# Per-level hand-off of the decayed attention score blocks from the tensor engine to the vector engine, with the first gate-projection matmul issued earlier

A Trainium2 kernel in raw Bass, reviewed for correctness before it was run.

## The reference

~~~python
import numpy as np
import jax
import jax.numpy as jnp
def _softmax(x, axis=-1):
    return jax.nn.softmax(x, axis=axis)
def _gelu(x):
    return jax.nn.gelu(x, approximate=True)
def _silu(x):
    return jax.nn.silu(x)
def _sigmoid(x):
    return jax.nn.sigmoid(x)
def _layernorm(x, axis=-1, eps=1e-05):
    m = jnp.mean(x, axis=axis, keepdims=True)
    v = jnp.var(x, axis=axis, keepdims=True)
    return (x - m) / jnp.sqrt(v + eps)
def _scatter_add(tgt, idx, src, axis=0):
    return tgt.at[idx].add(src)
def _segment_sum(src, seg, n):
    return jax.ops.segment_sum(src, seg, n)
kernel_name = 'mk_perceiver_d1_seqx_r4_1ae3d5'
def setup_inputs(seed: int=0):
    np.random.seed(seed)
    _w = jnp.asarray
    def _rec_inputs():
        import jax
        import jax.numpy as jnp
        _rk = jax.random.key(seed)
        x = -0.0002928 + 1 * jax.random.normal(jax.random.fold_in(_rk, 1), (2, 64, 256), jnp.float32)
        _lenS = 64 - jax.random.randint(jax.random.fold_in(_rk, 7), (2,), 0, max(1, 64 // 4) + 1, jnp.int32)
        _lenS2 = 1024 - jax.random.randint(jax.random.fold_in(_rk, 8), (2,), 0, max(1, 1024 // 4) + 1, jnp.int32)
        _ctx_1024P = jax.random.normal(jax.random.fold_in(_rk, 11), (2, 16, 256), jnp.float32)
        _ctx_1024c = jax.random.dirichlet(jax.random.fold_in(_rk, 511), 0.3 * jnp.ones((16,), jnp.float32), (2, 1024))
        _ctx_1024t = jnp.einsum('bsk,bkd->bsd', _ctx_1024c, _ctx_1024P)
        _ctx_1024t = _ctx_1024t * jax.lax.rsqrt(jnp.mean(jnp.square(_ctx_1024t)) + 1e-12) * 0.953939
        ctx_1024 = -1.39393e-06 + 0.999914 * (_ctx_1024t + 0.3 * jax.random.normal(jax.random.fold_in(_rk, 611), (2, 1024, 256), jnp.float32))
        return (x, ctx_1024)
    x, ctx_1024 = _rec_inputs()
    def _L0_xattn_setup():
        import jax, jax.numpy as jnp
        import numpy as np
        B, NQ, NK, D = (2, 512, 512, 256)
        HEADS, DIM_HEAD = (16, 64)
        INNER = HEADS * DIM_HEAD
        DIM_OUT = 256
        key = jax.random.key(seed)
        ks = jax.random.split(key, 8)
        s = lambda fan_in: 1.0 / np.sqrt(fan_in)
        return {'x': jax.random.normal(ks[0], (B, NQ, D), jnp.float32), 'context': jax.random.normal(ks[1], (B, NK, D), jnp.float32), 'Wq': jax.random.normal(ks[2], (D, INNER), jnp.float32) * s(D), 'Wkv': jax.random.normal(ks[3], (D, 2 * INNER), jnp.float32) * s(D), 'null_key': jax.random.normal(ks[4], (DIM_HEAD,), jnp.float32), 'null_value': jax.random.normal(ks[5], (DIM_HEAD,), jnp.float32), 'Wout': jax.random.normal(ks[6], (INNER, DIM_OUT), jnp.float32) * s(INNER), 'bout': jnp.zeros((DIM_OUT,), jnp.float32)}
    _L0_xattn_all = _L0_xattn_setup()
    _L0_xattn_in = {k: v for k, v in _L0_xattn_all.items() if k in ('Wq', 'Wkv', 'null_key', 'null_value', 'Wout', 'bout')}
    del _L0_xattn_all
    def _L0_attn_setup():
        import jax, jax.numpy as jnp
        import numpy as np
        HEADS = 4
        EPS = 1e-05
        GATE_LOGIT_NORMALIZER = 16.0
        B, N, D = (4, 512, 256)
        DK, DV, R = (256, 512, 16)
        def _gla_scan(q, k, v, gk):
            dk, dv = (q.shape[1], v.shape[1])
            def step(S, inp):
                q_t, k_t, v_t, g_t = inp
                S = S * jnp.exp(g_t)[:, None] + k_t[:, None] * v_t[None, :]
                return (S, q_t @ S)
            S0 = jnp.zeros((dk, dv), q.dtype)
            _, o = jax.lax.scan(step, S0, (q, k, v, gk))
            return o
        key = jax.random.key(seed)
        ks = jax.random.split(key, 10)
        s = 0.02
        return {'x': jax.random.normal(ks[0], (B, N, D), jnp.float32), 'Wq': jax.random.normal(ks[1], (D, DK), jnp.float32) * s, 'Wk': jax.random.normal(ks[2], (D, DK), jnp.float32) * s, 'Wv': jax.random.normal(ks[3], (D, DV), jnp.float32) * s, 'Wg': jax.random.normal(ks[4], (D, DV), jnp.float32) * s, 'Wgk1': jax.random.normal(ks[5], (D, R), jnp.float32) * s, 'Wgk2': jax.random.normal(ks[6], (R, DK), jnp.float32) * s, 'bgk2': jnp.zeros((DK,), jnp.float32), 'Wo': jax.random.normal(ks[7], (DV, D), jnp.float32) * s, 'g_norm_weight': jnp.ones((DV // HEADS,), jnp.float32)}
    _L0_attn_all = _L0_attn_setup()
    _L0_attn_in = {k: v for k, v in _L0_attn_all.items() if k in ('Wq', 'Wk', 'Wv', 'Wg', 'Wgk1', 'Wgk2', 'bgk2', 'Wo', 'g_norm_weight')}
    del _L0_attn_all
    def _L0_ffn_setup():
        import jax, jax.numpy as jnp
        import numpy as np
        TOP_K = 2
        CAP_FACTOR = 1.25
        EPS = 1.1920929e-07
        key = jax.random.key(seed)
        ks = jax.random.split(key, 6)
        B, S, D, E, H = (8, 512, 256, 8, 1024)
        return {'hidden_states': jax.random.normal(ks[0], (B, S, D), jnp.float32), 'wg': jax.random.normal(ks[1], (D, E), jnp.float32) * 0.02, 'fc1_w': jax.random.normal(ks[2], (E, H, D), jnp.float32) * 0.02, 'fc1_b': jnp.zeros((E, H), jnp.float32), 'fc2_w': jax.random.normal(ks[3], (E, H, D), jnp.float32) * 0.02, 'fc2_b': jnp.zeros((E, D), jnp.float32), 'ln_gamma': jnp.ones((D,), jnp.float32), 'ln_beta': jnp.zeros((D,), jnp.float32)}
    _L0_ffn_all = _L0_ffn_setup()
    _L0_ffn_in = {k: v for k, v in _L0_ffn_all.items() if k in ('wg', 'fc1_w', 'fc1_b', 'fc2_w', 'fc2_b', 'ln_gamma', 'ln_beta')}
    del _L0_ffn_all
    return {'x': x, 'ctx_1024': ctx_1024, 'L0_xattn_Wq': _L0_xattn_in['Wq'], 'L0_xattn_Wkv': _L0_xattn_in['Wkv'], 'L0_xattn_null_key': _L0_xattn_in['null_key'], 'L0_xattn_null_value': _L0_xattn_in['null_value'], 'L0_xattn_Wout': _L0_xattn_in['Wout'], 'L0_xattn_bout': _L0_xattn_in['bout'], 'L0_attn_Wq': _L0_attn_in['Wq'], 'L0_attn_Wk': _L0_attn_in['Wk'], 'L0_attn_Wv': _L0_attn_in['Wv'], 'L0_attn_Wg': _L0_attn_in['Wg'], 'L0_attn_Wgk1': _L0_attn_in['Wgk1'], 'L0_attn_Wgk2': _L0_attn_in['Wgk2'], 'L0_attn_bgk2': _L0_attn_in['bgk2'], 'L0_attn_Wo': _L0_attn_in['Wo'], 'L0_attn_g_norm_weight': _L0_attn_in['g_norm_weight'], 'L0_ffn_wg': _L0_ffn_in['wg'], 'L0_ffn_fc1_w': _L0_ffn_in['fc1_w'], 'L0_ffn_fc1_b': _L0_ffn_in['fc1_b'], 'L0_ffn_fc2_w': _L0_ffn_in['fc2_w'], 'L0_ffn_fc2_b': _L0_ffn_in['fc2_b'], 'L0_ffn_ln_gamma': _L0_ffn_in['ln_gamma'], 'L0_ffn_ln_beta': _L0_ffn_in['ln_beta']}
def reference(x, ctx_1024, L0_xattn_Wq, L0_xattn_Wkv, L0_xattn_null_key, L0_xattn_null_value, L0_xattn_Wout, L0_xattn_bout, L0_attn_Wq, L0_attn_Wk, L0_attn_Wv, L0_attn_Wg, L0_attn_Wgk1, L0_attn_Wgk2, L0_attn_bgk2, L0_attn_Wo, L0_attn_g_norm_weight, L0_ffn_wg, L0_ffn_fc1_w, L0_ffn_fc1_b, L0_ffn_fc2_w, L0_ffn_fc2_b, L0_ffn_ln_gamma, L0_ffn_ln_beta):
    import jax
    import jax.numpy as jnp
    def _L0_xattn_ref(x, context, Wq, Wkv, null_key, null_value, Wout, bout):
        import jax, jax.numpy as jnp
        import numpy as np
        B, NQ, NK, D = (2, 512, 512, 256)
        HEADS, DIM_HEAD = (16, 64)
        INNER = HEADS * DIM_HEAD
        DIM_OUT = 256
        b = x.shape[0]
        scale = DIM_HEAD ** (-0.5)
        q = x @ Wq
        kv = context @ Wkv
        k, v = jnp.split(kv, 2, axis=-1)
        split_heads = lambda t: t.reshape(t.shape[0], t.shape[1], HEADS, DIM_HEAD).transpose(0, 2, 1, 3)
        q, k, v = map(split_heads, (q, k, v))
        nk = jnp.broadcast_to(null_key, (b, HEADS, 1, DIM_HEAD))
        nv = jnp.broadcast_to(null_value, (b, HEADS, 1, DIM_HEAD))
        k = jnp.concatenate((nk, k), axis=-2)
        v = jnp.concatenate((nv, v), axis=-2)
        q = jnp.tanh(q)
        k = jnp.tanh(k)
        sim = jnp.einsum('bhid,bhjd->bhij', q, k) * scale
        attn = jax.nn.softmax(sim, axis=-1)
        out = jnp.einsum('bhij,bhjd->bhid', attn, v)
        out = out.transpose(0, 2, 1, 3).reshape(b, -1, INNER)
        return out @ Wout + bout
    def _L0_attn_ref(x, Wq, Wk, Wv, Wg, Wgk1, Wgk2, bgk2, Wo, g_norm_weight):
        import jax, jax.numpy as jnp
        import numpy as np
        HEADS = 4
        EPS = 1e-05
        GATE_LOGIT_NORMALIZER = 16.0
        B, N, D = (4, 512, 256)
        DK, DV, R = (256, 512, 16)
        def _gla_scan(q, k, v, gk):
            dk, dv = (q.shape[1], v.shape[1])
            def step(S, inp):
                q_t, k_t, v_t, g_t = inp
                S = S * jnp.exp(g_t)[:, None] + k_t[:, None] * v_t[None, :]
                return (S, q_t @ S)
            S0 = jnp.zeros((dk, dv), q.dtype)
            _, o = jax.lax.scan(step, S0, (q, k, v, gk))
            return o
        b, n, d = x.shape
        h = HEADS
        dk = Wq.shape[1] // h
        dv = Wv.shape[1] // h
        split = lambda t, hd: t.reshape(b, n, h, hd).transpose(0, 2, 1, 3)
        q = split(x @ Wq, dk) * dk ** (-0.5)
        k = split(x @ Wk, dk)
        v = split(x @ Wv, dv)
        gk = jax.nn.log_sigmoid(x @ Wgk1 @ Wgk2 + bgk2) / GATE_LOGIT_NORMALIZER
        gk = split(gk, dk)
        o = jax.vmap(jax.vmap(_gla_scan))(q, k, v, gk)
        o = o.transpose(0, 2, 1, 3)
        g = (x @ Wg).reshape(b, n, h, dv)
        o = o * jax.lax.rsqrt(jnp.mean(o * o, axis=-1, keepdims=True) + EPS) * g_norm_weight
        o = o * (g * jax.nn.sigmoid(g))
        return o.reshape(b, n, h * dv) @ Wo
    def _L0_ffn_ref(hidden_states, wg, fc1_w, fc1_b, fc2_w, fc2_b, ln_gamma, ln_beta):
        import jax, jax.numpy as jnp
        import numpy as np
        TOP_K = 2
        CAP_FACTOR = 1.25
        EPS = 1.1920929e-07
        B, S, D = hidden_states.shape
        E = wg.shape[1]
        N = B * S
        k = TOP_K
        C = k * int(CAP_FACTOR * ((N + E - 1) // E))
        x = hidden_states.reshape(N, D)
        scores = jax.nn.softmax(x @ wg, axis=-1)
        gates, idx = jax.lax.top_k(scores, k)
        gates = gates / jnp.clip(jnp.sum(gates, -1, keepdims=True), EPS)
        masks = jax.nn.one_hot(idx, E, dtype=jnp.int32)
        counts = masks.sum(0)
        offsets = jnp.concatenate([jnp.zeros((1, E), jnp.int32), jnp.cumsum(counts, 0)[:-1]], 0)
        loc = jnp.cumsum(masks, 0) - 1 + offsets[None]
        loc_sel = (loc * masks).sum(-1)
        keep = loc_sel < C
        gates = gates * keep.astype(gates.dtype)
        pos = jnp.where(keep, idx * C + loc_sel, E * C)
        xk = jnp.broadcast_to(x[:, None, :], (N, k, D)).reshape(N * k, D)
        buf = jnp.zeros((E * C + 1, D), x.dtype).at[pos.reshape(-1)].set(xk)
        disp = buf[:E * C].reshape(E, C, D)
        h = jax.nn.silu(jnp.einsum('ecd,ehd->ech', disp, fc1_w) + fc1_b[:, None, :])
        y = jnp.einsum('ech,ehd->ecd', h, fc2_w) + fc2_b[:, None, :]
        ybuf = jnp.concatenate([y.reshape(E * C, D), jnp.zeros((1, D), y.dtype)], 0)
        combined = jnp.sum(gates[..., None] * ybuf[pos], axis=1)
        res = hidden_states + combined.reshape(B, S, D)
        mu = jnp.mean(res, -1, keepdims=True)
        var = jnp.var(res, -1, keepdims=True)
        return (res - mu) * jax.lax.rsqrt(var + 1e-05) * ln_gamma + ln_beta
    x = x + _L0_xattn_ref(_layernorm(x, axis=-1), ctx_1024, L0_xattn_Wq, L0_xattn_Wkv, L0_xattn_null_key, L0_xattn_null_value, L0_xattn_Wout, L0_xattn_bout)
    x = x + _L0_attn_ref(_layernorm(x, axis=-1), L0_attn_Wq, L0_attn_Wk, L0_attn_Wv, L0_attn_Wg, L0_attn_Wgk1, L0_attn_Wgk2, L0_attn_bgk2, L0_attn_Wo, L0_attn_g_norm_weight)
    x = x + _L0_ffn_ref(_layernorm(x, axis=-1), L0_ffn_wg, L0_ffn_fc1_w, L0_ffn_fc1_b, L0_ffn_fc2_w, L0_ffn_fc2_b, L0_ffn_ln_gamma, L0_ffn_ln_beta)
    return x
_drawn_inputs = setup_inputs
def setup_inputs(seed=0):
    import zlib
    import numpy as np
    out = dict(_drawn_inputs(seed))
    spreads = {'L0_xattn_bout': (0.0, 0.1),
     'L0_attn_bgk2': (0.0, 2.0),
     'L0_attn_g_norm_weight': (1.0, 0.6),
     'L0_ffn_fc1_b': (0.0, 0.789),
     'L0_ffn_fc2_b': (0.0, 0.272),
     'L0_ffn_ln_gamma': (1.0, 0.2),
     'L0_ffn_ln_beta': (0.0, 0.1)}
    factors = {'L0_xattn_null_key': 64.0,
     'L0_xattn_null_value': 29.797,
     'L0_attn_Wgk1': 8.0,
     'L0_attn_Wgk2': 8.0}
    for name, (base, spread) in spreads.items():
        noise = np.random.default_rng([zlib.crc32(name.encode()), seed]).standard_normal(out[name].shape)
        drawn = base * np.exp(spread * noise) if base else spread * noise
        out[name] = jnp.asarray(drawn.astype(out[name].dtype))
    for name, factor in factors.items():
        out[name] = (out[name] * factor).astype(out[name].dtype)
    return out
~~~

## The kernel before

This version passed the check below.

Parts that the change does not touch are left out, as marked.

~~~python
from contextlib import ExitStack
import numpy as np
import concourse.bass as bass
from concourse import mybir
F32 = mybir.dt.float32
F32R = mybir.dt.float32r
BF16 = mybir.dt.bfloat16
F16 = mybir.dt.float16
U32 = mybir.dt.uint32
ALU = mybir.AluOpType
ACT = mybir.ActivationFunctionType
AX = mybir.AxisListType
P = 128
B, S, D = 2, 64, 256
NK = 1024
H, DH = 16, 64
INNER = H * DH
DC = D // P
CK = 256
NC = NK // CK
KT = CK // P
G = 2
HG = H // G
PG = HG // 2
NPAIR = H // 2
PK = PG // KT
LH, LDK, LDV, LR = 4, 64, 128, 16
UNIT = 1024.0
SCORE_SCALE = DH ** -0.5 / UNIT ** 2
LEVELS = [32, 16, 8, 4, 2, 1]
NL = len(LEVELS)
GATE_NORM = 16.0
E, FH = 8, 1024
FC = FH // P
N_TOK = B * S
EX = E + 4
CAP = 2 * int(1.25 * ((N_TOK + E - 1) // E))
SLOTS = 64
LN_EPS = 1e-5
GATE_EPS = 1.1920929e-07
assert B * S == P and CAP <= SLOTS
C_EYE, C_ONES, C_STRICT, C_IOTA8, C_FIRST, C_MASK, C_DECAY, C_SLOT = 0, 128, 256, 384, 392, 400, 784, 1552
C_WIDTH = C_SLOT + E * SLOTS
# ... lines 44 to 63 left out
def block_kernel(nc, a, out):
    with ExitStack() as whole:
        def sem(name):
            return whole.enter_context(nc.semaphore(name))
        def alloc(stack, name, shape, dt=F32):
            return stack.enter_context(nc.sbuf_tensor(name, shape, dt))
        ps = whole.enter_context(nc.psum_tensor("ps", [P, 8, 512], F32))
# ... lines 71 to 87 left out
        xn = keep("xn", [P, D])
        xnT = keep("xnT", [P, DC, P])
        bout = keep("bout", [P, D])
        gamma = keep("gamma", [P, D])
# ... lines 92 to 96 left out
        w_lv = keep("w_lv", [P, DC, LH * LDV])
        w_lg = keep("w_lg", [P, DC, LH * LDV])
        w_lo = keep("w_lo", [P, LH, D + EX])
        w_loT = keep("w_loT", [P, DC, LH * LDV])
# ... lines 101 to 121 left out
        NE = 4
# ... lines 123 to 153 left out
        gate_l = alloc(lin, "gate_l", [P, 2, P], F32R)
        spans = alloc(lin, "spans", [P, NL * P], F32R)
        loT = alloc(lin, "loT", [P, 4, P])
        sides = alloc(lin, "sides", [P, 2, NL, P])
        fused_room = sides[:].rearrange("p j l t -> p (j l t)")
        w_fused = fused_room[:, 0:DC * D].rearrange("p (c n) -> p c n", c=DC)
# ... lines 160 to 260 left out
        spans_ready = sem("spans_ready")
        sides_ready = sem("sides_ready")
        hT_zero = sem("hT_zero")
        logit_psum = sem("logit_psum")
# ... lines 265 to 275 left out
        own_psum = sem("own_psum")
        lev_psum = sem("lev_psum")
        att_ready = sem("att_ready")
        lo_psum = sem("lo_psum")
# ... lines 280 to 317 left out
        NU = len(units)
        STEPS = NU * KT
        AHEAD = KT + 1
        def mix_bank(half, g):
            return 2 * half + g
        K_BANK, S_BANK = 4, 6
        NULL_BANK = 5
        Q_BANK = (1, 0, 2, 3)
        SPREAD_BANK = (6, 7, 1, 0)
        Y_BANK = (2, 5)
# ... lines 328 to 337 left out
        def _(sp):
            def load_ctxT(n):
                if n >= 2:
                    if n == 2:
                        sp.wait_ge(first_ready, 1)
                    else:
                        sp.wait_ge(ctxT_ready, n - 2)
                sp.dma_start(stage_t[:, n % 2], a["ctxT"][n]).then_inc(ld_ctxT[n % 2], 16)
# ... lines 346 to 394 left out
            sp.dma_start(w_lv[:], chunked("lWv")).then_inc(ld_lin, 16)
            sp.dma_start(w_lg[:], chunked("lWg")).then_inc(ld_lin, 16)
            sp.dma_start(w_lo[:, :, 0:D], chunked("lWo")).then_inc(ld_lin, 16)
            sp.dma_start(w_loT[:], chunked("lWoT")).then_inc(ld_lin, 16)
# ... lines 399 to 424 left out
        def _(pool):
# ... lines 426 to 455 left out
            for n in range(3):
                if n == 0:
# ... lines 458 to 477 left out
                    nc.gpsimd.memset(w_rc[:, :, E:EX], -1.0 / D).then_inc(w_rc_ready, 1)
                    nc.gpsimd.tensor_copy(spans[:], const[:, C_DECAY:C_DECAY + NL * P]).then_inc(spans_ready, 1)
                if n == 2:
                    pool.wait_ge(rstd_ready, 3)
# ... lines 482 to 640 left out
        def _(dve):
            V = nc.vector
# ... lines 643 to 681 left out
            def add_to_sum(s):
# ... lines 683 to 685 left out
                if c == 0:
                    V.tensor_copy(total, src).then_inc(esum_ready, 1)
                else:
                    dve.wait_ge(esum_ready, s - 2 * G + 1)
                    V.tensor_tensor(total, total, src, ALU.add).then_inc(esum_ready, 1)
# ... lines 691 to 700 left out
            dve.wait_ge(xnT_psum, 1)
            V.tensor_copy(xnT[:], ps[:, 0, 0:DC * P].rearrange("p (c t) -> p c t", c=DC)).then_inc(xnT_ready, 1)
            split_wk(0)
            dve.wait_ge(ld_ctxT[0], 16)
# ... lines 705 to 720 left out
            for s in range(KT):
                low_exponentials(s)
                add_to_sum(s)
            for s in range(KT):
                low_keys(s + AHEAD)
            for u in range(1, NU):
                b, c, g = units[u]
                n = b * NC + c
                for s in range(KT * u, KT * (u + 1)):
                    low_exponentials(s)
                    add_to_sum(s)
                for kp in range(KT * u + AHEAD, min(KT * (u + 1) + AHEAD, STEPS)):
                    low_keys(kp)
                if u == NU - 2:
                    dve.wait_ge(ld_lin, 16 * 10)
                    link(V.tensor_reduce(gk_mean[0:LR, 0:1], w_gkT, AX.X, ALU.add))
                    link(V.tensor_scalar(gk_mean[0:LR, 1:2], gk_mean[0:LR, 0:1], 1.0 / D, None, ALU.mult))
                    V.tensor_scalar(w_gkT, w_gkT, gk_mean[0:LR, 1:2], None, ALU.subtract).then_inc(gk_centred, 1)
                if u == 4:
                    dve.wait_ge(nk_tanh, 1)
                    dve.wait_ge(null_zero, 1)
                    for r in range(2):
                        rows = slice(64 * r, 64 * r + 64)
                        link(V.tensor_scalar(null_two[rows, r, 0], null_kt[rows], UNIT, None, ALU.mult))
                        V.scalar_tensor_tensor(out=null_two[rows, r, 1], in0=null_kt[rows], scalar=UNIT,
                                               in1=null_two[rows, r, 0], op0=ALU.mult, op1=ALU.subtract).then_inc(nk_ready, 1)
                if u >= 2 and units[u - 2][1] == NC - 1:
                    evacuate(u - 2)
            dve.wait_ge(ld_small, 16 * (5 + E))
            V.tensor_tensor(x0[:], x0[:], bout[:], ALU.add).then_inc(x0_ready, 1)
            for g in range(G):
                dve.wait_ge(den_psum, g + 1)
                dve.wait_ge(null_ready, g + 1)
                link(V.tensor_tensor(share[:, g], ps[:, den_bank(g)].rearrange("p (j t) -> p j t", t=P),
                                     null_ex[:, PG * g:PG * (g + 1)], ALU.add))
                V.reciprocal(share[:, g], share[:, g]).then_inc(share_ready, 1)
            dve.wait_ge(ld_null_v, 16)
            for g in range(G):
                mine = mixedT[:, PG * g:PG * (g + 1)]
                dve.wait_ge(o_psum, g + 1)
                link(V.scalar_tensor_tensor(out=mine, in0=null_ex[:, PG * g:PG * (g + 1)], scalar=null_v[:],
                                            in1=ps[:, value_bank(g)].rearrange("p (j t) -> p j t", t=P), op0=ALU.mult,
                                            op1=ALU.add))
                dve.wait_ge(share_ready, g + 1)
                V.tensor_tensor(mine, mine, share[:, g], ALU.mult).then_inc(o_ready, 1)
            dve.wait_ge(wo_psum, 1)
            norm_stats(1, ps[:, 2, 0:D])
            V.tensor_copy(x1[:, 0:D], ps[:, 2, 0:D]).then_inc(x1_ready, 1)
            dve.wait_ge(aggr_ready, 1)
            dve.wait_ge(fused_psum, 1)
            normalise(1, xn[:], ps[:, 2, 0:D]).then_inc(xn_ready, 1)
            dve.wait_ge(w_sum_psum, 1)
            V.scalar_tensor_tensor(out=w_rc[:, :, 0:E], in0=ps[:, 7, 0:E].unsqueeze(1).broadcast_to([P, DC, E]), scalar=-1.0 / D,
                                   in1=w_route[:], op0=ALU.mult, op1=ALU.add).then_inc(w_rc_ready, 1)
            dve.wait_ge(xnT_psum, 2)
            V.tensor_copy(xnT[:], ps[:, 0, 0:DC * P].rearrange("p (c t) -> p c t", c=DC)).then_inc(xnT_ready, 1)
            dve.wait_ge(logit_psum, 1)
            for pair in range(2):
                half = slice(pair * P, (pair + 1) * P)
                V.scalar_tensor_tensor(out=gate[:, 3, half], in0=ps[:, 3, D + pair * P:D + (pair + 1) * P],
                                       scalar=stat[:, 1, 9:10], in1=gk_bias[:, half], op0=ALU.mult,
                                       op1=ALU.add).then_inc(logit_ready, 1)
            def split_gate(pair):
                half = slice(pair * P, (pair + 1) * P)
                dve.wait_ge(gln_ready, pair + 1)
                link(V.scalar_tensor_tensor(out=gate[:, 3, half], in0=gate[:, 3, half], scalar=0.0, in1=gate[:, 2, half],
                                            op0=ALU.min, op1=ALU.subtract))
                link(V.tensor_copy(gate_h[:, pair], gate[:, 3, half]))
                low_part(gate_l[:, pair], gate[:, 3, half], gate_h[:, pair]).then_inc(g_ready, 1)
            split_gate(0)
            split_gate(1)
            dve.wait_ge(lq_psum, 1)
            V.tensor_scalar(qk[:, :, P:2 * P], ps[:, 1, 0:2 * P].rearrange("p (j t) -> p j t", j=2), LDK ** -0.5, None,
                            ALU.mult).then_inc(lq_ready, 1)
            dve.wait_ge(lq_ready, 1)
            dve.wait_ge(lk_ready, 1)
            def decayed_sides(pair, n, dec):
                half = LEVELS[n]
                chosen = qk[:, pair, 0:2 * (P + half)].rearrange("p (w x) -> p w x", w=2)[:, :, 0:P]
                chosen = chosen.rearrange("p w (m y) -> p w m y", y=2 * half)[:, :, :, 0:half]
                V.tensor_tensor(sides[:, pair, n].rearrange("p (m w l) -> p w m l", w=2, l=half),
                                dec.rearrange("p (m w l) -> p w m l", w=2, l=half), chosen, ALU.mult).then_inc(sides_ready, 1)
            for pair in range(2):
                dve.wait_ge(dec_ready, pair + 1)
                for n in range(4):
                    decayed_sides(pair, n, ps[:, 6 + pair, n * P:(n + 1) * P])
            dve.wait_ge(dec_ready, 3)
            for pair in range(2):
                for n in range(4, NL):
                    at = (2 * pair + n - 4) * P
                    decayed_sides(pair, n, ps[:, 3, at:at + P])
            dve.wait_ge(own_psum, 1)
            own = ps[:, 4:6].rearrange("p b f -> p (b f)").rearrange("p (h y) -> p h y", y=256)
            V.tensor_tensor(att[:], own[:, :, 0:P], eye.unsqueeze(1).broadcast_to([P, LH, P]), ALU.mult).then_inc(att_ready, 1)
            for n, half in enumerate(LEVELS):
                dve.wait_ge(lev_psum, 1 + n // 4)
                both = ps[:, 0:2] if n < 4 else ps[:, 6:8]
                src = both.rearrange("p b f -> p (b f)").rearrange("p (h k q) -> p h k q", k=4, q=64)[:, :, n % 4]
                src = src.rearrange("p h (m l) -> p h m l", l=half)
                mask = const[:, C_MASK + 64 * n:C_MASK + 64 * n + 64].bitcast(U32).rearrange("p (m l) -> p m l", l=half)
                mask = mask.unsqueeze(1).broadcast_to([P, LH, 64 // half, half])
                dst = att[:].rearrange("p h (m w l) -> p h m w l", w=2, l=half)[:, :, :, 1, :]
                dve.wait_ge(att_ready, n + 1)
                V.copy_predicated(dst, mask, src).then_inc(att_ready, 1)
            dve.wait_ge(gtanh_ready, 1)
            link(V.scalar_tensor_tensor(out=silu[:], in0=silu[:], scalar=1.0, in1=ps[:, 2], op0=ALU.add,
                                        op1=ALU.mult))
            V.tensor_tensor(lo[:, 1].rearrange("p (h d) -> p h d", d=LDV),
                            silu[:].rearrange("p (h d) -> p h d", d=LDV),
                            gnorm[:].unsqueeze(1).broadcast_to([P, LH, LDV]), ALU.mult).then_inc(gain_ready, 1)
            dve.wait_ge(lr_ready, 1)
            dve.wait_ge(gain_ready, 1)
            for h in range(LH):
                V.scalar_tensor_tensor(out=lo[:, 2, h * LDV:(h + 1) * LDV],
                                       in0=ps[:, h // 2, (h % 2) * LDV:(h % 2 + 1) * LDV],
                                       scalar=lstat[:, 2, h:h + 1], in1=lo[:, 1, h * LDV:(h + 1) * LDV],
                                       op0=ALU.mult, op1=ALU.mult).then_inc(lo_ready, 1)
            dve.wait_ge(route_ready, 1)
            logits = route[:, 0:E]
            link(V.max(top[:], logits))
            link(V.max_index(top_idx[:], top[:], logits))
            V.tensor_tensor(pick[:], iota8.unsqueeze(1).broadcast_to([P, 2, E]),
                            top_idx[:, 0:2].unsqueeze(2).broadcast_to([P, 2, E]), ALU.is_equal).then_inc(pick_ready, 1)
            dve.wait_ge(sqx_ready, 1)
            V.tensor_scalar(xc, ps[:, 4, 0:D], route[:, E:E + 1], None, ALU.add).then_inc(xc_ready, 1)
            dve.wait_ge(loc_psum, 1)
            places = ps[:, 2, 0:2 * E].rearrange("p (k e) -> p k e", k=2)
            V.tensor_tensor(place[:], places, first_slot.unsqueeze(1).broadcast_to([P, 2, E]),
                            ALU.add)
            link(V.scalar_tensor_tensor(out=kept[:], in0=places, scalar=float(CAP), in1=pick[:], op0=ALU.is_lt,
                                        op1=ALU.mult))
            for k in range(2):
                ins = V.scalar_tensor_tensor(out=picked[:, k], in0=kept[:, k], scalar=1.0, in1=place[:, k],
                                             op0=ALU.mult, op1=ALU.mult, accum_out=slot[:, k:k + 1])
            link(ins)
            def one_hot(cols):
                link(V.tensor_scalar(onehot[:, cols], slot_no[:, cols], slot[:, 0:1], None, ALU.is_equal))
                V.scalar_tensor_tensor(out=onehot[:, cols], in0=slot_no[:, cols], scalar=slot[:, 1:2],
                                       in1=onehot[:, cols].bitcast(F32), op0=ALU.is_equal, op1=ALU.add).then_inc(oh_ready, 1)
            one_hot(slice(0, P))
            dve.wait_ge(xnh_ready, 1)
            V.scalar_tensor_tensor(out=xn_l[:], in0=xc, scalar=stat[:, 2, 9:10], in1=xn_h[:].bitcast(F32), op0=ALU.mult,
                                   op1=ALU.subtract).then_inc(xn_split, 1)
            V.tensor_scalar(below[:], top[:], top[:, 0:1], None, ALU.subtract).then_inc(below_ready, 1)
            V.tensor_tensor(x2[:], ps[:, 4, 0:D], beta[:], ALU.add).then_inc(x2_ready, 1)
            one_hot(slice(P, E * SLOTS))
            dve.wait_ge(top_exp_ready, 1)
            link(V.tensor_reduce(gate_sum[:, 1:2], top_exp[:, 0:2], AX.X, ALU.add))
            link(V.scalar_tensor_tensor(out=gate_sum[:, 2:3], in0=gate_sum[:, 0:1], scalar=GATE_EPS,
                                        in1=gate_sum[:, 1:2], op0=ALU.mult, op1=ALU.max))
            link(V.reciprocal(gate_sum[:, 3:4], gate_sum[:, 2:3]))
            link(V.tensor_scalar(gates[:], top_exp[:, 0:2], gate_sum[:, 3:4], None, ALU.mult))
            dve.wait_ge(xd_psum, 3)
            V.tensor_copy(xd[:, 0, P:], ps[:, 3, 0:E * SLOTS - P]).then_inc(xd_ready, 1)
            def gated_one_hot():
                for k in range(2):
                    ins = V.tensor_scalar(gated[:, k], slot_no, slot[:, k:k + 1], gates[:, k:k + 1], ALU.is_equal,
                                          ALU.mult)
                link(ins)
                V.tensor_tensor(gated[:, 0], gated[:, 0], gated[:, 1], ALU.add).then_inc(gated_ready, 1)
            dve.wait_ge(hT_zero, 1)
            def bias_and_silu(n):
                for half in range(2):
                    chunks = slice(4 * half, 4 * half + 4)
                    dve.wait_ge(hidT_psum, 2 * n + half + 1)
                    if n >= 1:
                        dve.wait_ge(hT_ready, 2 * (n - 1) + half + 1)
                    bias = b1[:, 2 * n:2 * n + 2, chunks].rearrange("p e c -> p c e").unsqueeze(3)
                    V.tensor_tensor(hu[:, chunks],
                                    ps[:, 6 + half].rearrange("p (c e s) -> p c e s", c=4, e=2)[:, :, :, 0:CAP],
                                    bias.broadcast_to([P, 4, 2, CAP]), ALU.add).then_inc(hu_ready, 1)
                for half in range(2):
                    chunks = slice(4 * half, 4 * half + 4)
                    dve.wait_ge(ht_ready, 2 * n + half + 1)
                    if n >= 2:
                        dve.wait_ge(y_psum, n - 1)
                    V.scalar_tensor_tensor(out=hT[:, n % 2, chunks, :, 0:CAP], in0=ht[:, chunks], scalar=1.0,
                                           in1=hu[:, chunks], op0=ALU.add, op1=ALU.mult).then_inc(hT_ready, 1)
            def rows_out(n):
                dve.wait_ge(y_psum, n + 1)
                if n >= 2:
                    dve.wait_ge(c_psum, n - 1)
                V.scalar_tensor_tensor(out=ysb[:, n % 2], in0=ps[:, Y_BANK[n % 2], 0:D], scalar=0.5, in1=b2[:, n],
                                       op0=ALU.mult, op1=ALU.add).then_inc(y_ready, 1)
            bias_and_silu(0)
            gated_one_hot()
            rows_out(0)
            bias_and_silu(1)
            rows_out(1)
            bias_and_silu(2)
            bias_and_silu(3)
# ... lines 912 to 923 left out
        def _(pe):
            MM = nc.tensor.matmul
            def warm(n, bank):
                for _ in range(n):
                    MM(ps[:, bank], warmer[:, 0:P], warmer[:], start=True, stop=True)
            def transpose_xn(n):
                pe.wait_ge(xn_ready, n + 1)
# ... lines 931 to 938 left out
            def project_keys(kp):
# ... lines 940 to 942 left out
                if n == 0:
                    pe.wait_ge(first_ready, 1)
                else:
                    pe.wait_ge(ctxT_ready, n)
                pe.wait_ge(wk_ready[KT * g + i], 1)
# ... lines 948 to 988 left out
            def denominators(g):
                pe.wait_ge(ld_const, 16)
                pe.wait_ge(fold_ready, G * (B - 1) + g + 1)
                for j in range(PG):
                    for r in range(2):
                        h = HG * g + 2 * j + r
                        last = MM(ps[64 * r:64 * r + 64, den_bank(g), j * P:(j + 1) * P], ones[:, 0:DH],
                                  ex_sum[:, h].rearrange("p b q -> p (b q)"), start=True, stop=True)
                last.then_inc(den_psum, 1)
            def values(g):
# ... lines 999 to 1011 left out
            def output(g):
                if g == 0:
                    pe.wait_ge(x0_ready, 1)
                    pe.wait_ge(mixT_last, DC)
                    MM(ps[:, 2, 0:D], eye, x0[:], start=True, stop=False)
                pe.wait_ge(o_ready, g + 1)
                for n in range(4 * g, 4 * g + 4):
                    last = MM(ps[:, 2, 0:D], mixedT[:, n], w_out[:, n], start=False, stop=n == FC - 1)
                if g == G - 1:
                    last.then_inc(wo_psum, 1)
            def project_queries(g):
                pe.wait_ge(ld_wq[g], 16)
                for half in range(2):
                    cols = slice(half * CK, (half + 1) * CK)
                    for c in range(DC):
                        last = MM(ps[:, Q_BANK[2 * g + half], 0:CK], xnT[:, c], w_q[:, g, c, cols], start=c == 0, stop=c == DC - 1)
                    last.then_inc(q_psum, 1)
            def spread_queries(m):
                pe.wait_ge(q_tanh, m + 1)
                for k in range(2):
                    heads = slice(4 * m + 2 * k, 4 * m + 2 * k + 2)
                    last = nc.tensor.transpose(ps[:, SPREAD_BANK[m], k * P:(k + 1) * P],
                                               queries[:, heads].rearrange("p h d -> p (h d)"), eye)
                last.then_inc(qT_psum, 1)
            def null_scores(g):
                pe.wait_ge(nk_ready, 2)
                if g:
                    pe.wait_ge(null_ready, g)
                for part, (k, q) in enumerate(((0, 0), (1, 0), (0, 1))):
                    for r in range(2):
                        last = MM(ps[64 * r:64 * r + 64, NULL_BANK], null_two[:, r, k],
                                  q_two[:, g, q].rearrange("p j t -> p (j t)"), start=part == 0, stop=part == 2)
                last.then_inc(null_psum, 1)
            pe.wait_ge(warmer_ready, 1)
            warm(7, 7)
            pe.wait_ge(ld_eye, 16)
            transpose_xn(0)
            warm(2, 7)
            pe.wait_ge(xnT_ready, 1)
            project_queries(0)
            project_queries(1)
            spread_queries(0)
            spread_queries(1)
            project_keys(0)
            project_keys(1)
            spread_queries(2)
            spread_queries(3)
            project_keys(2)
            scores(0)
            for s in range(KT):
                project_keys(s + AHEAD)
            pe.wait_ge(q_ready, 4)
            for s in range(KT):
                weighted_sum(s)
            for u in range(1, NU):
                scores(u)
                for kp in range(KT * u + AHEAD, min(KT * (u + 1) + AHEAD, STEPS)):
                    project_keys(kp)
                if u == NU - 1:
                    pe.wait_ge(k_ready, STEPS)
                    denominators(0)
                    null_scores(0)
                if u == 1:
                    weighted_sum(KT)
                elif u == 2:
                    weighted_sum(KT + 1)
                else:
                    for s in range(KT * (u - 1), KT * u):
                        weighted_sum(s)
                        if s == KT * (NU - 1) - 1:
                            null_scores(1)
            weighted_sum(STEPS - 2)
            weighted_sum(STEPS - 1)
            denominators(1)
            values(0)
            values(1)
            output(0)
            output(1)
            pe.wait_ge(ld_lin, 16 * 10)
            pe.wait_ge(ld_const, 16)
            pe.wait_ge(gk_centred, 1)
            for c in range(DC):
                last = MM(ps[:, 6, c * D:(c + 1) * D], w_gkT[:, c * P:(c + 1) * P], w_gk2[0:LR], start=True, stop=True)
            last.then_inc(fused_psum, 1)
            pe.wait_ge(x1_ready, 2)
            for c in range(DC):
                last = nc.tensor.transpose(ps[:, 4, c * P:(c + 1) * P], x1[:, c * P:(c + 1) * P], eye)
            last.then_inc(x1T_psum, 1)
            for c in range(DC):
                last = MM(ps[:, 7, 0:E], ones, w_route[:, c], start=c == 0, stop=c == DC - 1)
            last.then_inc(w_sum_psum, 1)
            transpose_xn(1)
            pe.wait_ge(fused_ready, 1)
            pe.wait_ge(x1T_ready, 1)
            for c in range(DC):
                last = MM(ps[:, 3, D:2 * D], x1T[:, c], w_fused[:, c], start=c == 0, stop=c == DC - 1)
            last.then_inc(logit_psum, 1)
            pe.wait_ge(xnT_ready, 2)
            def query_or_key(w, weight, j):
                for c in range(DC):
                    last = MM(ps[:, (1, 5)[w], j * P:(j + 1) * P], weight[:, c, j * P:(j + 1) * P],
                              xnT[:, c], start=c == 0, stop=c == DC - 1)
                return last
            query_or_key(0, w_lq, 0)
            query_or_key(0, w_lq, 1).then_inc(lq_psum, 1)
            query_or_key(1, w_lk, 0)
            query_or_key(1, w_lk, 1).then_inc(qk_psum, 1)
            def decay_sums(dst, pair, cols):
                MM(dst, gate_h[:, pair], spans[:, cols], start=True, stop=False)
                return MM(dst, gate_l[:, pair], spans[:, cols], start=False, stop=True)
            pe.wait_ge(spans_ready, 1)
            pe.wait_ge(g_ready, 1)
            decay_sums(ps[:, 6], 0, slice(0, 4 * P)).then_inc(dec_psum, 1)
            MM(ps[:, 2], xnT[:, 0], w_lg[:, 0], start=True, stop=False)
            pe.wait_ge(g_ready, 2)
            pe.wait_ge(w_rc_ready, 2)
            decay_sums(ps[:, 7], 1, slice(0, 4 * P)).then_inc(dec_psum, 1)
            for pair in range(2):
                last = decay_sums(ps[:, 3, 2 * pair * P:2 * (pair + 1) * P], pair, slice(4 * P, NL * P))
            last.then_inc(dec_psum, 1)
            MM(ps[:, 2], xnT[:, 1], w_lg[:, 1], start=False, stop=True).then_inc(g_psum, 1)
            pe.wait_ge(lq_ready, 1)
            pe.wait_ge(lk_ready, 1)
            for pair in range(2):
                for r in range(2):
                    rows = slice(64 * r, 64 * r + 64)
                    last = MM(ps[:, 4 + r, 256 * pair:256 * pair + P], qk[rows, pair, 0:P], qk[rows, pair, P:2 * P],
                              start=True, stop=True)
            last.then_inc(own_psum, 1)
            def level(pair, n):
                half = LEVELS[n]
                bank, at = (0 if n < 4 else 6), 256 * pair + 64 * (n % 4)
                for r in range(2):
                    rows = slice(64 * r, 64 * r + 64)
                    right = sides[rows, pair, n].rearrange("p (m w l) -> p m w l", w=2, l=half)[:, :, 1, :]
                    last = MM(ps[:, bank + r, at:at + 64], sides[rows, pair, n], right, start=True, stop=True)
                return last
            for n in range(4):
                pe.wait_ge(sides_ready, n + 1)
                level(0, n)
            for n in range(4):
                pe.wait_ge(sides_ready, 4 + n + 1)
                last = level(1, n)
            last.then_inc(lev_psum, 1)
            pe.wait_ge(sides_ready, 12)
            for n in range(4, NL):
                level(0, n)
                last = level(1, n)
            last.then_inc(lev_psum, 1)
            MM(ps[:, 3], xnT[:, 0], w_lv[:, 0], start=True, stop=False)
            MM(ps[:, 3], xnT[:, 1], w_lv[:, 1], start=False, stop=True).then_inc(v_psum, 1)
            pe.wait_ge(att_ready, 1)
            def route_weights(heads):
                for h in heads:
                    for c in range(DC):
                        last = MM(ps[:, 5, h * EX:(h + 1) * EX], w_loT[:, c, h * LDV:(h + 1) * LDV], w_rc[:, c],
                                  start=c == 0, stop=c == DC - 1)
                return last
            route_weights((0, 1))
            pe.wait_ge(v_ready, 1)
            for h in range(LH):
                pe.wait_ge(att_ready, NL + 1)
                last = MM(ps[:, h // 2, (h % 2) * LDV:(h % 2 + 1) * LDV], att[:, 2 * (h % 2) + h // 2], lv[:, h * LDV:(h + 1) * LDV],
                          start=True, stop=True)
                if h % 2:
                    last.then_inc(lo_psum, 1)
            MM(ps[:, 4, 0:D + EX], eye, x1[:], start=True, stop=False)
            for c in range(DC):
                MM(ps[:, 4, D:D + EX], x1T[:, c], w_rc[:, c], start=False, stop=False,
                   skip_group_check=True)
            route_weights((2, 3)).then_inc(w_lr_psum, 1)
            for h in range(LH):
                pe.wait_ge(lo_ready, h + 1)
                last = nc.tensor.transpose(ps[:, 6 + h // 2, (h % 2) * P:(h % 2 + 1) * P], lo[:, 2, h * P:(h + 1) * P], eye)
                if h % 2:
                    last.then_inc(loT_psum, 1)
            for h in range(LH):
                pe.wait_ge(loT_ready, h // 2 + 1)
                if h == 0:
                    pe.wait_ge(w_lr_ready, 1)
                last = MM(ps[:, 4, 0:D + EX], loT[:, h], w_lo[:, h], start=False, stop=h == LH - 1)
            last.then_inc(lw_psum, 1)
            warm(3, 7)
            pe.wait_ge(triangle_ready, 2)
            pe.wait_ge(pick_ready, 1)
            MM(ps[:, 2, 0:2 * E], strict_b[:], pick[:].rearrange("p k e -> p (k e)"), start=True, stop=False,
               skip_group_check=True)
            MM(ps[:, 2, E:2 * E], ones_b[:], pick[:, 0], start=False, stop=True, skip_group_check=True).then_inc(loc_psum, 1)
            warm(8, 7)
            def dispatch(dst, c, cols):
                MM(dst, xn_h[:, c * P:(c + 1) * P], onehot[:, cols], start=True, stop=False)
                return MM(dst, xn_l[:, c * P:(c + 1) * P], onehot[:, cols], start=False, stop=True)
            pe.wait_ge(xn_ready, 3)
            pe.wait_ge(oh_ready, 1)
            for c in range(DC):
                MM(ps[:, (6, 5)[c], 0:P], xn[:, c * P:(c + 1) * P], onehot[:, 0:P].bitcast(F32), start=True,
                   stop=True).then_inc(xd_psum, 1)
            def up(n):
                for j in range(2):
                    pe.wait_ge(ld_exp[2 * n + j], 32)
                for half in range(2):
                    if n:
                        pe.wait_ge(hid_ready, 2 * (n - 1) + half + 1)
                    for c in range(DC):
                        if n == 0:
                            pe.wait_ge(xd_ready, c + 1)
                        for j in range(2):
                            e = 2 * n + j
                            last = MM(ps[SLOTS * j:SLOTS * (j + 1), half], xd[:, c, e * SLOTS:(e + 1) * SLOTS],
                                      w1[e][:, c, half * 512:(half + 1) * 512], start=c == 0, stop=c == DC - 1)
                    last.then_inc(f1_psum, 1)
            def turn(n):
                for half in range(2):
                    pe.wait_ge(hid_ready, 2 * n + half + 1)
                    if n:
                        pe.wait_ge(hu_ready, 2 * (n - 1) + half + 1)
                    for c in range(4):
                        last = nc.tensor.transpose(ps[:, 6 + half, c * P:(c + 1) * P],
                                                   hid[:, (4 * half + c) * P:(4 * half + c + 1) * P], eye)
                    last.then_inc(hidT_psum, 1)
            def down(n):
                pe.wait_ge(hT_ready, 2 * n + 2)
                if n >= 2:
                    pe.wait_ge(y_ready, n - 1)
                for c in range(FC):
                    for j in range(2):
                        last = MM(ps[SLOTS * j:SLOTS * (j + 1), Y_BANK[n % 2], 0:D], hT[:, n % 2, c, j], w2[2 * n + j][:, c],
                                  start=c == 0, stop=c == FC - 1)
                last.then_inc(y_psum, 1)
            def combine(n):
                pe.wait_ge(y_ready, n + 1)
                if n == 0:
                    pe.wait_ge(gatedT_ready, 1)
                MM(ps[:, 4, 0:D], gatedT[:, n], ysb[:, n % 2], start=False, stop=n == E // 2 - 1).then_inc(c_psum, 1)
            up(0)
            pe.wait_ge(x2_ready, 1)
            MM(ps[:, 4, 0:D], eye, xn[:], start=True, stop=False)
            pe.wait_ge(xn_split, 1)
            pe.wait_ge(oh_ready, 2)
            for c in range(DC):
                dispatch(ps[:, (3, 5)[c], 0:E * SLOTS - P], c, slice(P, E * SLOTS)).then_inc(xd_psum, 1)
            turn(0)
            pe.wait_ge(xd_ready, 4)
            up(1)
# ... lines 1256 to 1272 left out
_PLAIN = {
# ... lines 1274 to 1278 left out
def kernel(**inputs):
# ... lines 1280 to 1294 left out
    null_k[:] = np.tile(v["L0_xattn_null_key"], 2)[:, None]
    arrays["null_k"], arrays["null_v"] = null_k, np.tile(v["L0_xattn_null_value"], 2)[:, None]
    const = shape_constants()
    arrays["eye"], arrays["const"] = const[:, C_EYE:C_EYE + P], const[:, C_ONES:]
    nc = _bacc.Bacc("TRN2", target_bir_lowering=False, num_devices=1)
    feed, a = {}, {}
    for name, x in arrays.items():
        feed[f"in_{name}"] = x = np.ascontiguousarray(x)
        a[name] = nc.dram_tensor(f"in_{name}", x.shape, mybir.dt.from_np(x.dtype), kind="ExternalInput").ap()
    out = nc.dram_tensor("out_x", (P, D), F32, kind="ExternalOutput").ap()
# ... lines 1305 to 1308 left out
~~~

## The change

The gated linear attention builds its score matrix from six levels of decayed blocks, which the tensor engine computes into PSUM and the vector engine merges into `att` under masks. The change runs both head pairs of a level together and raises `lev_psum` once per level, so the merge of level n can begin while later levels are still being multiplied. It also issues the first `w_lg` matmul before the waits for the gate, so that the tensor engine has work while the gate is prepared.

~~~diff
--- before.py
+++ after.py
@@ -812,9 +812,9 @@
             dve.wait_ge(own_psum, 1)
             own = ps[:, 4:6].rearrange("p b f -> p (b f)").rearrange("p (h y) -> p h y", y=256)
             V.tensor_tensor(att[:], own[:, :, 0:P], eye.unsqueeze(1).broadcast_to([P, LH, P]), ALU.mult).then_inc(att_ready, 1)
             for n, half in enumerate(LEVELS):
-                dve.wait_ge(lev_psum, 1 + n // 4)
+                dve.wait_ge(lev_psum, n + 1)
                 both = ps[:, 0:2] if n < 4 else ps[:, 6:8]
                 src = both.rearrange("p b f -> p (b f)").rearrange("p (h k q) -> p h k q", k=4, q=64)[:, :, n % 4]
                 src = src.rearrange("p h (m l) -> p h m l", l=half)
                 mask = const[:, C_MASK + 64 * n:C_MASK + 64 * n + 64].bitcast(U32).rearrange("p (m l) -> p m l", l=half)
@@ -1118,12 +1118,12 @@
             query_or_key(1, w_lk, 1).then_inc(qk_psum, 1)
             def decay_sums(dst, pair, cols):
                 MM(dst, gate_h[:, pair], spans[:, cols], start=True, stop=False)
                 return MM(dst, gate_l[:, pair], spans[:, cols], start=False, stop=True)
+            MM(ps[:, 2], xnT[:, 0], w_lg[:, 0], start=True, stop=False)
             pe.wait_ge(spans_ready, 1)
             pe.wait_ge(g_ready, 1)
             decay_sums(ps[:, 6], 0, slice(0, 4 * P)).then_inc(dec_psum, 1)
-            MM(ps[:, 2], xnT[:, 0], w_lg[:, 0], start=True, stop=False)
             pe.wait_ge(g_ready, 2)
             pe.wait_ge(w_rc_ready, 2)
             decay_sums(ps[:, 7], 1, slice(0, 4 * P)).then_inc(dec_psum, 1)
             for pair in range(2):
@@ -1145,20 +1145,12 @@
                     rows = slice(64 * r, 64 * r + 64)
                     right = sides[rows, pair, n].rearrange("p (m w l) -> p m w l", w=2, l=half)[:, :, 1, :]
                     last = MM(ps[:, bank + r, at:at + 64], sides[rows, pair, n], right, start=True, stop=True)
                 return last
-            for n in range(4):
-                pe.wait_ge(sides_ready, n + 1)
+            for n in range(NL):
+                pe.wait_ge(sides_ready, 4 + n + 1 if n < 4 else 8 + NL - 4 + n - 4 + 1)
                 level(0, n)
-            for n in range(4):
-                pe.wait_ge(sides_ready, 4 + n + 1)
-                last = level(1, n)
-            last.then_inc(lev_psum, 1)
-            pe.wait_ge(sides_ready, 12)
-            for n in range(4, NL):
-                level(0, n)
-                last = level(1, n)
-            last.then_inc(lev_psum, 1)
+                level(1, n).then_inc(lev_psum, 1)
             MM(ps[:, 3], xnT[:, 0], w_lv[:, 0], start=True, stop=False)
             MM(ps[:, 3], xnT[:, 1], w_lv[:, 1], start=False, stop=True).then_inc(v_psum, 1)
             pe.wait_ge(att_ready, 1)
             def route_weights(heads):
~~~

## The check

The check is the build for the chip, then a run in the instruction-level simulator with its race detector on. The run must end, and the outputs must be finite and agree with the reference within bounds. The ways it can end:

A. it passes
B. a data race: two accesses to the same memory (SBUF, PSUM or DRAM) that nothing orders, a PSUM bank conflict among them
C. a semaphore race: a wait that different increments can meet, or an increment or clear that is not ordered with a wait and can change what the wait sees
D. deadlock or hang: instructions wait on each other for ever, whether the build finds the cycle, the simulator stops, or the run times out
E. NaN or inf turns up in an output or on the way
F. wrong values: finite, but they differ from the reference by more than the check allows
G. a read of memory that was never written or still holds another tile's data, or an access out of bounds
H. the build refuses the kernel: no space, an operand or instruction that the hardware rules do not allow, or a check of the builder such as low-precision accumulation
I. the chip stops the program with an error

## The review, before the run

**Counts of `sides_ready`.** The vector engine raises it in this order: pair 0 levels 0–3 give 1–4, pair 1 levels 0–3 give 5–8, pair 0 levels 4–5 give 9–10, pair 1 levels 4–5 give 11–12. The new wait evaluates to 5, 6, 7, 8 for n = 0..3, then 11 and 12. Each value covers both pairs of that level. Safe.

**Counts of `lev_psum`.** Six increments, all from the tensor engine in program order, meet waits 1..6 in the merge loop. No shown wait exceeds the total. The side products do not wait on `lev_psum`, so no cycle appears.

**Bytes of the level blocks.** `level(pair, n)` writes 64 columns at `256 * pair + 64 * (n % 4)` in banks `bank + r`. The merge reads slice `n % 4` of the same two banks. `lev_psum >= n + 1` covers every byte of level n. The bytes of different levels in a bank pair are disjoint. At byte level this is ordered.

**Banks of the level blocks. This is the place that deserves the least trust.** Levels 0–3 all live in banks 0 and 1, and levels 4–5 in banks 6 and 7.
- The old code raised `lev_psum` once per bank pair and waited for `1 + n // 4`. The vector engine therefore never read banks 0 and 1 until the last write to them had finished.
- Now `dve.wait_ge(lev_psum, n + 1)` with n = 0 releases `V.copy_predicated(dst, mask, src)` on banks 0 and 1 after level 0 alone.
- Levels 1–3 still have twelve matmuls to write into those same banks, on all 128 partitions. Their waits are `sides_ready` 6, 7 and 8, which order them after earlier vector work. Nothing orders them before the level 0 copy, or the copy after them.
- Level 4's copy against level 5's matmuls repeats the pattern in banks 6 and 7.

The Trainium skill's PSUM page says that two engines on one bank and quadrant collide even at different addresses, and that the hardware does not arbitrate.

Timing may hide it. Four more side products and the `own` product stand between side 8 and the first copy, so the matmuls are often done by then. That is luck rather than a semaphore, and a detector that works from ordering will not accept it.

The rest of the shown kernel keeps one hand-off per bank. `lo_psum` and `loT_psum` rise every second head, and `f1_psum` and `hidT_psum` rise once per half. This suggests that the bank rule is enforced.

**Reuse of banks 6 and 7.** The decay factors there are read by sides 1–8. Level 4 waits for 11. Safe.

**Reuse of bank 3.** It is read up to side 12. The `w_lv` matmuls follow level 5, which waits for 12. Safe.

**Reuse of banks 0 and 1 after the merge.** The value matmuls wait for `att_ready` at `NL + 1`. Safe.

**Moved matmul `MM(ps[:, 2], xnT[:, 0], w_lg[:, 0], ...)`.**
- `xnT` is covered by `pe.wait_ge(xnT_ready, 2)`, and `w_lg` by the earlier `ld_lin` wait of 160.
- The shown vector reads of bank 2 end with `normalise(1, ...)`, whose `xn_ready` precedes `transpose_xn(1)`.
- The accumulation group stays open across writes to other banks only, as it did before. An unseen scalar-engine read of bank 2 is a small remaining risk.

**Row tiles.** r = 0 and r = 1 go to different banks, so two row tiles never write one bank.

**Numerics and uninitialised reads.** The same operands and the same `start=True, stop=True` matmuls run in another order. No partial sum is lost, and every byte the merge reads has been written.

Chances: A 9%, B 85%, C 1%, D 1%, E 0.5%, F 1%, G 1%, H 0.5%, I 1%.

Forecast: B

## The result

The version failed with a data race.

~~~text
PsumBankConflict: PSUM bank conflict (core 0): DVE READ(ps) and the earlier PE WRITE(ps) both use PSUM bank 0, partitions 0-31, and nothing orders them: the earlier instruction is PE instruction #1487 and engine DVE is only synchronized with PE instructions through #1476. Two engines may not access one 2048-byte PSUM bank within the same 32-partition quadrant at the same time, reads included and whether or not their bytes overlap (here partitions 0-127 on PE and 0-127 on DVE): the bank is one single-ported RAM per partition and the hardware does not arbitrate. On trn2 the NEFF runs to completion and NRT reports TRAINIUM_NC_ERROR_TYPE_PSUM_COLLISION (NRT_EXEC_COMPLETED_WITH_ERR, code 1004), a colliding read can return corrupted data and a colliding Activation or DVE write is mostly dropped; measured for every pairing of a PE write, an Activation read or write and a DVE read or write in one block, clean across quadrants and across banks. Order the two with a semaphore wait, or put them on different banks. (neuron-cc's scheduler fences such pairs, in a pass concourse does not run; Tile serializes the accesses to each PSUM bank.)
Prior Instruction I-2905 :  PE Matmult out=[dt.float32@ps_set+448:[[4096, 128], [1, 64]]] in=[dt.float32@sides_set+1156:[[1536, 64], [8, 16], [1, 4]], dt.float32@sides_set+1152:[[1536, 64], [1, 128]]] start_tensor_calc=True stop_tensor_calc=True tile_size=(64, 128) tile_position=(0, 0) 
Current Instruction I-1031 : DVE CopyPredicated wait:S[att_ready]>=1 out=[dt.float32@att_set+32:[[512, 128], [64, 8], [1, 32]]] in=[dt.uint32@const_set+400:[[2064, 128], [0, 4], [1, 64]], dt.float32@ps_set:[[4096, 128], [256, 4], [1, 64]]]  update:S[att_ready]++1
~~~

## The repair

A later version passed the same check. Against the failing version:

~~~diff
--- before.py
+++ after.py
@@ -23,18 +23,19 @@
 HG = H // G
 PG = HG // 2
 NPAIR = H // 2
 PK = PG // KT
 LH, LDK, LDV, LR = 4, 64, 128, 16
 UNIT = 1024.0
 SCORE_SCALE = DH ** -0.5 / UNIT ** 2
 LEVELS = [32, 16, 8, 4, 2, 1]
 NL = len(LEVELS)
+FIRST = 2
 GATE_NORM = 16.0
 E, FH = 8, 1024
 FC = FH // P
 N_TOK = B * S
 EX = E + 4
 CAP = 2 * int(1.25 * ((N_TOK + E - 1) // E))
 SLOTS = 64
 LN_EPS = 1e-5
 GATE_EPS = 1.1920929e-07
@@ -807,21 +808,21 @@
             dve.wait_ge(dec_ready, 3)
             for pair in range(2):
                 for n in range(4, NL):
                     at = (2 * pair + n - 4) * P
                     decayed_sides(pair, n, ps[:, 3, at:at + P])
             dve.wait_ge(own_psum, 1)
             own = ps[:, 4:6].rearrange("p b f -> p (b f)").rearrange("p (h y) -> p h y", y=256)
             V.tensor_tensor(att[:], own[:, :, 0:P], eye.unsqueeze(1).broadcast_to([P, LH, P]), ALU.mult).then_inc(att_ready, 1)
             for n, half in enumerate(LEVELS):
-                dve.wait_ge(lev_psum, n + 1)
-                both = ps[:, 0:2] if n < 4 else ps[:, 6:8]
-                src = both.rearrange("p b f -> p (b f)").rearrange("p (h k q) -> p h k q", k=4, q=64)[:, :, n % 4]
+                dve.wait_ge(lev_psum, 1 if n < FIRST else 2)
+                both = ps[:, 0:2] if n < FIRST else ps[:, 6:8]
+                src = both.rearrange("p b f -> p (b f)").rearrange("p (h k q) -> p h k q", k=4, q=64)[:, :, n if n < FIRST else n - FIRST]
                 src = src.rearrange("p h (m l) -> p h m l", l=half)
                 mask = const[:, C_MASK + 64 * n:C_MASK + 64 * n + 64].bitcast(U32).rearrange("p (m l) -> p m l", l=half)
                 mask = mask.unsqueeze(1).broadcast_to([P, LH, 64 // half, half])
                 dst = att[:].rearrange("p h (m w l) -> p h m w l", w=2, l=half)[:, :, :, 1, :]
                 dve.wait_ge(att_ready, n + 1)
                 V.copy_predicated(dst, mask, src).then_inc(att_ready, 1)
             dve.wait_ge(gtanh_ready, 1)
             link(V.scalar_tensor_tensor(out=silu[:], in0=silu[:], scalar=1.0, in1=ps[:, 2], op0=ALU.add,
                                         op1=ALU.mult))
@@ -1134,28 +1135,36 @@
             pe.wait_ge(lk_ready, 1)
             for pair in range(2):
                 for r in range(2):
                     rows = slice(64 * r, 64 * r + 64)
                     last = MM(ps[:, 4 + r, 256 * pair:256 * pair + P], qk[rows, pair, 0:P], qk[rows, pair, P:2 * P],
                               start=True, stop=True)
             last.then_inc(own_psum, 1)
             def level(pair, n):
                 half = LEVELS[n]
-                bank, at = (0 if n < 4 else 6), 256 * pair + 64 * (n % 4)
+                bank, at = (0 if n < FIRST else 6), 256 * pair + 64 * (n if n < FIRST else n - FIRST)
                 for r in range(2):
                     rows = slice(64 * r, 64 * r + 64)
                     right = sides[rows, pair, n].rearrange("p (m w l) -> p m w l", w=2, l=half)[:, :, 1, :]
                     last = MM(ps[:, bank + r, at:at + 64], sides[rows, pair, n], right, start=True, stop=True)
                 return last
-            for n in range(NL):
-                pe.wait_ge(sides_ready, 4 + n + 1 if n < 4 else 8 + NL - 4 + n - 4 + 1)
+            pe.wait_ge(sides_ready, 4 + FIRST)
+            for n in range(FIRST):
                 level(0, n)
-                level(1, n).then_inc(lev_psum, 1)
+                last = level(1, n)
+            last.then_inc(lev_psum, 1)
+            pe.wait_ge(sides_ready, 8)
+            for n in range(FIRST, NL):
+                if n == 4:
+                    pe.wait_ge(sides_ready, 12)
+                level(0, n)
+                last = level(1, n)
+            last.then_inc(lev_psum, 1)
             MM(ps[:, 3], xnT[:, 0], w_lv[:, 0], start=True, stop=False)
             MM(ps[:, 3], xnT[:, 1], w_lv[:, 1], start=False, stop=True).then_inc(v_psum, 1)
             pe.wait_ge(att_ready, 1)
             def route_weights(heads):
                 for h in heads:
                     for c in range(DC):
                         last = MM(ps[:, 5, h * EX:(h + 1) * EX], w_loT[:, c, h * LDV:(h + 1) * LDV], w_rc[:, c],
                                   start=c == 0, stop=c == DC - 1)
                 return last
~~~

## Which parts matter

Each of these was run through the same check:

- only the part of the repair at lines 32 to 32 (from `GATE_NORM = 16.0`) of the failing version: failed with a data race, as before
- the repair without its part at lines 816 to 818 (from `dve.wait_ge(lev_psum, n + 1)`) of the failing version: deadlocked ("DeadlockException: Deadlock detected! / simulate(): machine quiescent with 53 timeline(s) still parked — deadlock: /   core 0 I-1036: parked on SemWait { wait: SyncWait { sync_type: semaphore, id: 206, ant_name: Some("lev_psum"), wait_mode: sem_ge_imm, wait_value: Some(3), wait_reg: None }, receive_overhead_ns: 11 }")
- the repair without its part at lines 1143 to 1143 (from `bank, at = (0 if n < 4 else 6), 256 * pair + 64 * (n % 4)`) of the failing version: failed with a data race, as before
- the repair without its part at lines 1149 to 1152 (from `for n in range(NL):`) of the failing version: failed with a data race ("PsumBankConflict: PSUM bank conflict (core 0): PE WRITE(ps) and the earlier DVE READ(ps) both use PSUM bank 7, partitions 0-31, and nothing orders them: the earlier instruction is DVE instruction #155 and engine PE is only synchronized with DVE instructions through #154. Two engines may not access one 2048-byte PSUM bank within the same 32-partition quadrant at the same time, reads included and whether or not their bytes overlap (here partitions 0-127 on DVE and 0-127 on PE): the bank is one single-ported RAM per partition and the hardware does not arbit")

## Why

**Fault.** In the failing version `level(pair, n)` puts levels 0–3 in banks 0 and 1, from `bank, at = (0 if n < 4 else 6), 256 * pair + 64 * (n % 4)`. The changed PE loop ends each trip with `level(1, n).then_inc(lev_psum, 1)`, and the merge waits with `dve.wait_ge(lev_psum, n + 1)`. At n = 0 that wait covers level 0 only, yet `V.copy_predicated(dst, mask, src)` reads banks 0 and 1. Levels 1–3 write other columns of the same banks, and no wait orders those writes with this read. PSUM accesses by two engines must be ordered per bank and quadrant, so disjoint columns do not help.

**The message.** The DVE instruction reads `ps_set` from offset 0 and writes `att_set+32`. That is level 0, whose `half` is 32. The PE write at `ps_set+448` is 256 * 1 + 64 * 3, so pair 1 of level 3 with r = 0, in bank 0.

Each level issues four matmuls: pair 0 with r = 0 and 1, then pair 1 with r = 0 and 1. If level 0 ends at #1476, levels 1 and 2 take #1477–#1484, level 3 pair 0 takes #1485–#1486, and pair 1 with r = 0 is #1487. This agrees with "only synchronized with PE instructions through #1476". The named matmul is the last write to bank 0 among levels 0–3, and the tool calls it the earlier access. PE had therefore run ahead in the simulation, and the complaint is about missing order.

**Repair.** `FIRST = 2` splits the levels again: 0–1 in banks 0 and 1, 2–5 in banks 6 and 7. `lev_psum` rises twice, each time after the last level matmul of a bank pair, and the merge waits for 1 or 2 accordingly. Every merge read then follows all level writes to its banks. This is a cure. It still lets the merge start after two levels.

**What the part runs show.**
- The constant alone changes nothing: the race is as before.
- Without the merge lines the kernel deadlocks. In the merge loop the wait for n = 2 asks for `lev_psum` 3. The repaired PE loop, which comes before its own `pe.wait_ge(att_ready, NL + 1)`, raises it only twice. The tool shows the wait parked at value 3.
- Without the `bank, at` line the race stays. Levels 2 and 3 still go to banks 0 and 1 after the first increment.
- Without the loop lines, level 2 goes to banks 6 and 7 behind `sides_ready` 7. The eighth side product, pair 1 level 3, still reads its decay factors from bank 7. The tool reports that bank, with DVE #155 against #154. The repair's `pe.wait_ge(sides_ready, 8)` closes this hazard, which the new bank layout creates.

The constant, the merge lines, the bank line and the loop therefore belong together. The moved `w_lg` matmul has nothing to do with the fault: the repair leaves it where the change put it and passes.

**Not settled.** In the failing version level 4's read against level 5's writes in banks 6 and 7 has the same shape, but the run stopped earlier. A smaller repair would keep six increments and wait with `4 if n < 4 else 6`; not run. No run shows whether either hand-off saves time.

## On a chip

Yes, if the two accesses meet in time: the Trainium skill's PSUM page says that a VectorE read overlapping a TensorE write in one bank and quadrant is not arbitrated, lets the run go to its end but complete with status 1004, and mostly returns wrong data, which would here go into `att`. How often they would overlap on a chip in this kernel is not shown.

## The review in hindsight

The review forecast B, named the right place, and named the pair of accesses the tool reported. The deciding step came after it found the bytes of the levels disjoint and ordered. It then asked the question again per bank, noting that the old code raised `lev_psum` "once per bank pair" and that twelve matmuls of levels 1–3 still had to write banks 0 and 1.

It also judged timing correctly. It allowed that the matmuls might usually be finished by the first copy, and said that a detector working from ordering would not accept that. The report fits: the matmul it names is the last write to bank 0 in those levels, already counted as the earlier access.

Its clearance of the moved `w_lg` matmul is borne out by the repaired version, which keeps the move. Its remark that level 4 against level 5 repeats the pattern follows from the code, but no run reached it. There is no real flaw in the argument.

## What to carry to other kernels

When a change makes a PSUM hand-off finer, check the new semaphore grain against the bank layout: a reader released after part of a bank must not overlap another engine still writing the rest of it in the same quadrant, even in other columns. For each group that is released separately, check whether a group still to be written shares its bank and quadrant, and if so whether a wait orders the read and the later writes; here the repair gave each group its own pair of banks. When results are moved to other banks to achieve this, check again what earlier readers those banks have, and change the increments and the waits together; here leaving out one part gave a new race and leaving out another a deadlock.
